# A change to a kernel

A Trainium2 kernel in raw Bass. Each change is traced through the code before it is run; then its result is given, and at the end why.

## The inputs

From the reference program:

~~~python
kernel_name = 'mk_xattn_ffn_d2_seqx_r4_f7cc3b'
~~~

The reference program's inputs, by name, type and shape:

~~~text
x: float32 [4, 512, 256]
ctx_1024: float32 [4, 512, 256]
mask_1x1xSxS_fk0: float32 [1, 1, 512, 512]
mask_Bx1x1xS_ff1: float32 [4, 1, 1, 512]
L0_xattn_wq1: float32 [256, 256]
L0_xattn_bq1: float32 [256]
L0_xattn_wk1: float32 [256, 256]
L0_xattn_bk1: float32 [256]
L0_xattn_wv1: float32 [256, 256]
L0_xattn_bv1: float32 [256]
L0_xattn_wo1: float32 [256, 256]
L0_xattn_bo1: float32 [256]
L0_xattn_wq2: float32 [256, 256]
L0_xattn_bq2: float32 [256]
L0_xattn_wk2: float32 [256, 256]
L0_xattn_bk2: float32 [256]
L0_xattn_wv2: float32 [256, 256]
L0_xattn_bv2: float32 [256]
L0_xattn_wo2: float32 [256, 256]
L0_xattn_bo2: float32 [256]
L0_xattn_w_ff1: float32 [256, 1024]
L0_xattn_b_ff1: float32 [1024]
L0_xattn_w_ff2: float32 [1024, 256]
L0_xattn_b_ff2: float32 [256]
L0_xattn_g1: float32 [256]
L0_xattn_be1: float32 [256]
L0_xattn_g2: float32 [256]
L0_xattn_be2: float32 [256]
L0_xattn_g3: float32 [256]
L0_xattn_be3: float32 [256]
L0_ffn_weight_q: int8 [256, 256]
L0_ffn_weight_scale: float32 [256]
L0_ffn_bias: float32 [256]
L1_xattn_wq_w: float32 [256, 256]
L1_xattn_wq_b: float32 [256]
L1_xattn_wk_w: float32 [256, 256]
L1_xattn_wk_b: float32 [256]
L1_xattn_wv_w: float32 [256, 256]
L1_xattn_wv_b: float32 [256]
L1_xattn_dense_w: float32 [256, 256]
L1_xattn_dense_b: float32 [256]
L1_ffn_router_w: float32 [16, 256]
L1_ffn_gate_up_w: float32 [16, 256, 512]
L1_ffn_down_w: float32 [16, 256, 256]
L1_ffn_shared_gate_w: float32 [512, 256]
L1_ffn_shared_up_w: float32 [512, 256]
L1_ffn_shared_down_w: float32 [256, 512]
~~~

## The kernel

This version passes the check below. Parts that the changes do not touch are left out, as marked.

~~~python
import itertools
from contextlib import ExitStack
import concourse.bass as bass
from concourse import mybir
ALU = mybir.AluOpType
ACT = mybir.ActivationFunctionType
AX = mybir.AxisListType
F32 = mybir.dt.float32
BF16 = mybir.dt.bfloat16
I8 = mybir.dt.int8
I32 = mybir.dt.int32
U32 = mybir.dt.uint32
B, S, D, H = 4, 512, 256, 16
DEPTH = D // H
P = 128
QT = S // P
KD = D // P
DFF = 1024
FT = DFF // P
NE, EH = 16, 256
# ... lines 21 to 36 left out
HT = SH // P
TOPK = 2
TILES = 2 * B * S // P + NE - 1
SLOTS = B * S
NOWHERE = 4.0 * SLOTS
EARLY_SHARED = 1
# ... lines 43 to 69 left out
def batch_order():
# ... lines 71 to 105 left out
    for n, first in enumerate(START):
# ... lines 107 to 195 left out
        if a == 2:
# ... lines 197 to 209 left out
            else:
# ... lines 211 to 214 left out
                for m, step in enumerate((2.25, 3.25, 4.5, 6)):
                    place(e + step, ("hid", 0, m))
# ... lines 217 to 262 left out
def jobs_read(kind, *at):
# ... lines 264 to 277 left out
    if kind == "hid":
# ... lines 279 to 302 left out
def build(nc, x, ctxT, am, amT, pmrow, pmcol, wqkv, wo, bqk, brow, bff1, wff1, wff2, wi8,
          routerT, gate_up, down, sgT, suT, sdT, out):
    t_scr = nc.dram_tensor("t_scr", [B, S, D], F32, kind="Internal").ap()
    tag_scr = nc.dram_tensor("tag_scr", [NE * SLOTS, 2], F32, kind="Internal").ap()
    stack_scr = nc.dram_tensor("stack_scr", [NB, 2, H, DEPTH, NPAIR, S], BF16, kind="Internal").ap()
    lasting = ExitStack()
    def held(name, shape, dt):
        return lasting.enter_context(nc.sbuf_tensor(name, shape, dt))
    cnt = held("cnt", [P, NE], F32)
    identf = held("identf", [P, P], F32)
    acc = held("acc", [P, TT, D], F32)
# ... lines 314 to 319 left out
    s_dn = mask0[:, QT:QT + 2, :].rearrange("p a (b n) -> p (a b) n", n=D)
    swish = mask0[:, QT + 2:QT + 4, :]
    with ExitStack() as phase:
        def sb(name, shape, dt):
            return phase.enter_context(nc.sbuf_tensor(name, shape, dt))
        def sbs(name, shape, dt, count=B):
            return [sb(f"{name}{p}", shape, dt) for p in range(count)]
        def sem(name):
            return phase.enter_context(nc.semaphore(name))
# ... lines 329 to 332 left out
        w_qkv = sb("w_qkv", [P, ATT, 3, KD, D], F32)
        w_o = sb("w_o", [P, ATT, KD, D], F32)
        w_i8 = sb("w_i8", [P, KD * D // 4], I32)
        w_i8b = sb("w_i8b", [P, KD, D], BF16)
        w_router = sb("w_router", [P, KD, NE], F32)
# ... lines 338 to 340 left out
        b_row = sb("b_row", [P, NROW, D], F32)
# ... lines 342 to 345 left out
        iota_e = sb("iota_e", [P, NE], F32)
        ones_b = sb("ones_b", [P, P], BF16)
        before = sb("before", [P, P], BF16)
        R = [acc[:, p * QT:(p + 1) * QT, :] for p in range(B)]
        T = sbs("T", [P, QT, D], F32)
# ... lines 351 to 359 left out
        hid = [ff_h[:, HT * p:HT * (p + 1), :] for p in range(EARLY_SHARED)]
# ... lines 361 to 381 left out
        lg = sb("lg", [P, QT, NE], F32)
# ... lines 383 to 385 left out
        sel = sbs("sel", [P, 2, QT, NE], F32, 2)
        both = sbs("both", [P, QT, NE], BF16, 2)
        ranks = sb("ranks", [P, QT, NE], F32)
        route = sbs("route1", [P, QT, 4], F32)
        slotf = sb("slotf", [P, QT, 2], F32)
        bank = [phase.enter_context(nc.psum_tensor(f"bank{i}", [P, 512], F32)) for i in range(8)]
        bankS, bankT, bankO, bankM = bank[0:NS], bank[NS:NS + NT], bank[NS + NT], bank[NS + NT + 1:]
# ... lines 393 to 448 left out
        EARLY, LATE = 2 * 16, 4 * 16
# ... lines 450 to 454 left out
        with nc.Block() as block:
            @block.sync
            def _(sp):
# ... lines 458 to 547 left out
                for kind, *at in ORDER:
# ... lines 549 to 568 left out
                    elif kind == "blank":
                        sp.wait_ge(consts_pool, 10)
                        sp.dma_start(tag_scr.rearrange("(p q) c -> p (q c)", p=P)
                                     .rearrange("p (q c) -> p q c", c=2 * KD * DEPTH),
                                     blank[:, :].unsqueeze(1)
                                     .broadcast_to([P, NE * SLOTS // P // (KD * DEPTH), 2 * KD * DEPTH]))\
# ... lines 575 to 589 left out
            def _(pool):
                pool.memset(identf[:, :], 0.0).then_inc(consts_pool, 1)
                pool.memset(identb[:, :], 0.0).then_inc(consts_pool, 1)
                pool.wait_ge(consts_pool, 2)
                for m in (identf, identb):
                    pool.affine_select(out=m[:, :], in_=m[:, :], compare_op=ALU.not_equal, fill=1.0, base=0,
                                       pattern=[[-1, P]], channel_multiplier=1).then_inc(consts_pool, 1)
                pool.iota(iota_e[:, :], [[1, NE]], base=0, channel_multiplier=0,
# ... lines 598 to 602 left out
                pool.affine_select(out=before[:, :], in_=ones_b[:, :], compare_op=ALU.is_gt, fill=0.0, base=0,
                                   pattern=[[1, P]], channel_multiplier=-1).then_inc(consts_pool, 1)
                pool.memset(blank[:, :], NOWHERE).then_inc(consts_pool, 1)
                pool.iota(tags[:, :, :, 0], [[P, TT], [0, 2]], base=0, channel_multiplier=1,
# ... lines 607 to 612 left out
                def root(p, i):
                    pool.wait_ge(ve_ready[p], i + 1)
                    pool.tensor_scalar(shift[p][:, :], mv[p][:, :, 0], -1.0, 0.0, ALU.mult, ALU.add)
# ... lines 616 to 618 left out
                    pool.tensor_tensor(shift[p][:, :], shift[p][:, :], rstd[p][:, :], ALU.mult)\
                        .then_inc(rstd_ready[p], 1)
                def cut(n, what, m):
# ... lines 622 to 626 left out
                    link(pool.tensor_scalar(s[:, 1, :], r, 1.0, 0.0, ALU.mult, ALU.add))
                    pool.tensor_tensor(s[:, 2, :], r, s[:, 1, :], ALU.subtract).then_inc(part_ready, 1)
                def minus(i):
# ... lines 630 to 633 left out
                    link(pool.tensor_scalar(MR[:, i % 2, 0, :], r, 1.0, 0.0, ALU.mult, ALU.add))
                    link(pool.tensor_tensor(r, r, MR[:, i % 2, 0, :], ALU.subtract))
                    link(pool.tensor_scalar(MR[:, i % 2, 1, :], r, 1.0, 0.0, ALU.mult, ALU.add))
                    pool.tensor_tensor(MR[:, i % 2, 2, :], r, MR[:, i % 2, 1, :], ALU.subtract)\
                        .then_inc(mr_ready, 1)
                def norm(p, t):
                    pool.wait_ge(hn_ready[p], 4)
                    if (p, t) == (0, 0):
                        pool.wait_ge(late_in, LATE)
                    link(pool.tensor_tensor(T[p][:, t, :], T[p][:, t, :], b_row[:, GAIN + 2, :], ALU.mult))
                    pool.tensor_tensor(T[p][:, t, :], T[p][:, t, :], b_row[:, BETA + 2, :], ALU.add)\
                        .then_inc(norm_ready, 1)
                def quantise(p):
                    pool.wait_ge(xrec_ready, p + 1)
                    for t in range(QT):
                        ins = pool.tensor_scalar(T[p][:, t, :], T[p][:, t, :], xrec[:, t:t + 1], MAGIC,
                                                 ALU.mult, ALU.add)
                    ins.then_inc(grid_ready, 1)
                def step_of(p):
                    pool.wait_ge(amax_ready, p + 1)
                    pool.tensor_scalar(xscale[p][:, :], amax[:, :], 1e-6, 1.0 / 127.0, ALU.max, ALU.mult)\
                        .then_inc(xscale_ready, 1)
                def masks(p, i, t):
                    if t == 0:
# ... lines 658 to 660 left out
                        link(pool.tensor_scalar(col, col, -1.0, 0.0, ALU.mult, ALU.add))
                    m = mb[p % 2][:, QT * i + t, :]
                    if i == 0:
                        link(pool.tensor_tensor(m, m, pm_row[:, :], ALU.mult))
                        ins = pool.tensor_scalar(m, m, 1.0, NEG, ALU.add, ALU.mult)
                        if t == QT - 1:
                            ins.then_inc(mask_ready[0], 1)
                    else:
                        link(pool.tensor_scalar(m, m, pm_col[p][:, t:t + 1], 1.0, ALU.mult, ALU.add))
                        pool.tensor_scalar(m, m, NEG, 0.0, ALU.mult, ALU.add).then_inc(mask_ready[1], 1)
                def affine(p, i, half):
                    if (p, i) == (0, 1):
                        pool.wait_ge(late_in, LATE)
                    pool.wait_ge(hn_ready[p], i + 1)
                    rows = R[p][:, 2 * half:2 * half + 2, :]
                    for op, row_of in ((ALU.mult, GAIN), (ALU.add, BETA)):
                        ins = pool.tensor_tensor(rows, rows, b_row[:, row_of + i - 1, :].unsqueeze(1)
                                                 .broadcast_to([P, 2, D]), op)
                        if op is ALU.mult:
# ... lines 680 to 682 left out
                def residual(p, i, half):
# ... lines 684 to 691 left out
                    ins = pool.tensor_tensor(rows, rows, b_row[:, row_of, :].unsqueeze(1)
                                             .broadcast_to([P, 2, D]), ALU.add)
                    if half:
                        ins.then_inc(res_ready[p], 1)
                def dispatch(p, t):
                    pool.wait_ge(route_ready[p], 1)
                    pool.wait_ge(blanked, 16)
                    for k in range(2):
                        pool.indirect_dma_start(tag_scr, bass.IndirectOffsetOnAxis(slot[:, p * QT + t, k:k + 1], 0),
# ... lines 701 to 723 left out
            def _(act):
                def read(name, dst, func=ACT.Identity, **kw):
# ... lines 726 to 730 left out
                def column(n, what, m):
# ... lines 732 to 735 left out
                    act.activation(parts[:, j % 2, 0, :], bankM[BANK[("col", n, what, m)]][:, :], ACT.Identity,
# ... lines 737 to 743 left out
                def normalise(p, i, t):
# ... lines 745 to 747 left out
                    ins = act.activation(dst[:, t, :], src[:, t, :], ACT.Identity,
# ... lines 749 to 773 left out
                for kind, *at in ORDER:
# ... lines 775 to 782 left out
                    elif kind == "round":
                        p = at[0]
                        act.wait_ge(clamped, p + 1)
                        act.activation(xq[p], T[p][:, :, :], ACT.Identity, bias=minus_magic[:, 0:1])\
# ... lines 787 to 811 left out
            def _(pe):
# ... lines 813 to 816 left out
                def turn(kind, src, *at):
                    kd = at[-1]
                    m = bank_free((kind, *at))
                    for t in range(QT):
                        ins = pe.transpose(m[:, t * P:(t + 1) * P], src[:, t, kd * P:(kd + 1) * P], identf[:, :])
# ... lines 822 to 829 left out
                def tokens(name, half, src, w, nk, which=(0, 1), ks=None):
                    b = bank_free(name)
                    for i in which:
                        t = 2 * half + i
                        for k in ks or range(nk):
                            ins = pe.matmul(b[:, i * D:(i + 1) * D], src[:, k, t * P:(t + 1) * P], w[:, k, :],
# ... lines 836 to 867 left out
                def score_t(u, j):
# ... lines 869 to 884 left out
                    if on_pe:
                        if g == 0:
                            pe.wait_ge(mask_ready[1], QT * n + kt + 1)
                        pe.matmul(bankT[e % NT][:, :], identf[:, :], mb[n % 2][:, QT + kt, :],
# ... lines 889 to 910 left out
                def maxima_turned(i):
                    m = score_bank("max", i)
                    pe.wait_ge(s_read, (i + 1) * HG * QT)
                    pe.transpose(m[0:HG * QT, 0:P], Mx[:, i % 2, :, :].rearrange("p h t -> p (h t)"),
                                 identf[:, :]).then_inc(max_full, 1)
                def output_turned(i):
                    m = score_bank("oT", i)
                    pe.wait_ge(o_read, i + 1)
                    for t in range(QT):
                        ins = pe.transpose(m[:, t * P:(t + 1) * P],
                                           oT[:, i % 2, t * P:(t + 1) * P], identf[:, :])
                    ins.then_inc(out_full, 1)
                pe.wait_ge(consts_pool, 9)
                for i in range(WARM):
                    pe.matmul(bankT[0][:, 0:P], identf[:, :], identf[:, :], start=True, stop=True)
                pe.wait_ge(early_in, EARLY)
                for kind, *at in ORDER:
# ... lines 928 to 944 left out
                    elif kind == "col":
                        n, what, m, kd = at
                        if n == B:
                            pe.wait_ge(late_in, LATE)
# ... lines 949 to 953 left out
                    elif kind == "out":
                        n, half, i = at
                        if n == 0 and half == 0:
                            pe.wait_ge(late_in, LATE)
# ... lines 958 to 973 left out
                    elif kind == "down":
                        read_done(pe, ("up", p, HT - 1))
                        tokens(("down", *at[0:2]), at[1], hid[p], s_dn, HT, (at[2],))
# ... lines 977 to 988 left out
                    elif kind == "logits":
                        read_done(pe, ("turn", p, NORMS - 1, KD - 1))
                        m = bank_free(("logits", p))
                        for t in range(QT):
                            for kd in range(KD):
                                ins = pe.matmul(m[:, t * NE:(t + 1) * NE], hT[p][:, kd, t * P:(t + 1) * P],
                                                w_router[:, kd, :], start=(kd == 0), stop=(kd == KD - 1))
                        ins.then_inc(m_full, 1)
                    elif kind == "rank":
                        m = bank_free(("rank", p))
                        pe.wait_ge(both_ready[p], 1)
                        for t in range(QT + 1):
                            for e in range(min(t + 1, QT)):
                                ins = pe.matmul(m[:, t * NE:(t + 1) * NE], (before if e == t else ones_b)[:, :],
# ... lines 1003 to 1005 left out
            def _(dve):
# ... lines 1007 to 1047 left out
                def first_mask():
                    dve.wait_ge(pm_in[0], 32)
                    link(dve.tensor_scalar(pm_row[:, :], pm_row[:, :], -1.0, None, ALU.mult))
                    dve.wait_ge(mask_in[0][0], 16)
                    for qt in range(QT):
                        m = mb[0][:, qt, :]
                        link(dve.tensor_tensor(m, m, pm_row[:, :], ALU.mult))
                        ins = dve.tensor_scalar(m, m, 1.0, NEG, ALU.add, ALU.mult)
# ... lines 1056 to 1071 left out
                def take_values(n, half):
# ... lines 1073 to 1077 left out
                    for i in range(2):
                        ins = dve.tensor_tensor(V[VALUES[n]][:, 2 * half + i, :, 0:DEPTH],
                                                m[:, i * D:(i + 1) * D].rearrange("p (h d) -> p h d", h=H),
# ... lines 1081 to 1114 left out
                def merge(i):
# ... lines 1116 to 1120 left out
                    ins = dve.tensor_tensor(o.rearrange("p t (h c) -> p t h c", h=HG), m[:, :, :, 0:DEPTH],
                                            rsum[:, i % 2, :, :].unsqueeze(3).broadcast_to([P, QT, HG, DEPTH]),
                                            ALU.mult)
# ... lines 1124 to 1135 left out
                def hidden(p, m):
# ... lines 1137 to 1139 left out
                    left(dve.tensor_tensor(hid[p][:, m, :], bank_of(("up", p, m))[:, :], e, ALU.mult), ("up", p, m))
                for kind, *at in ORDER:
# ... lines 1142 to 1165 left out
                    elif kind == "val":
                        take_values(*at)
                    elif kind == "add":
                        n, a = at[0], at[0] // B
                        dve.wait_ge(res_ready[p], RES[(0, 1, 5)[a]])
                        add("out", n, R[p], (R if a == 2 else T)[p], at[1])
                    elif kind == "ffadd":
                        dve.wait_ge(res_ready[p], RES[2])
                        add("ff2", p, R[p], T[p], at[1])
                    elif kind == "hid":
                        hidden(*at)
                    elif kind == "sadd":
                        dve.wait_ge(hn_ready[p], NORMS)
                        add("down", p, R[p], R[p], at[1])
                    elif kind == "i8turned":
                        m = bank_of(("i8T", p))
                        left(dve.tensor_copy(xqT[p].rearrange("p k s -> p (k s)"), m[:, :].bitcast(BF16)),
                             ("i8T", p))
                    elif kind == "i8add":
                        half = at[1]
                        m = bank_of(("i8", p, half))
                        for i in range(2):
                            t = 2 * half + i
                            ins = dve.scalar_tensor_tensor(out=T[p][:, t, :], in0=m[:, i * D:(i + 1) * D],
                                                           scalar=xscale[p][:, t:t + 1], in1=b_row[:, I8S, :],
                                                           op0=ALU.mult, op1=ALU.mult)
                        left(ins, ("i8", p, half))
                        read_done(dve, ("i8", p, half))
                        dve.wait_ge(res_ready[p], RES[4])
                        rows = slice(2 * half, 2 * half + 2)
                        link(dve.tensor_tensor(R[p][:, rows, :], T[p][:, rows, :], R[p][:, rows, :], ALU.add))
                    elif kind == "top":
                        m = bank_of(("logits", p))
                        left(dve.tensor_copy(lg[:, :, :].rearrange("p t e -> p (t e)"), m[:, 0:QT * NE]),
                             ("logits", p))
                        read_done(dve, ("logits", p))
                        if p:
                            dve.wait_ge(gate_sem[p - 1], 1)
                        else:
                            dve.wait_ge(consts_pool, 9)
                        for t in range(QT):
                            ins = dve.max(top[:, t, :], lg[:, t, :])
                        ins.then_inc(top_ready[p], 1)
                        dve.wait_ge(top_ready[p], 1)
                        for t in range(QT):
                            ins = dve.max_index(topi[:, t, :], top[:, t, :], lg[:, t, :])
                        link(ins)
                        link(dve.tensor_copy(route[p][:, :, 0:2], topi[:, :, 0:2]))
                        for t in range(QT):
                            for k in range(2):
                                ins = dve.tensor_scalar(sel[p % 2][:, k, t, :], iota_e[:, :], route[p][:, t, k:k + 1],
                                                        None, ALU.is_equal)
                        link(ins)
                        dve.tensor_tensor(both[p % 2][:, :, :], sel[p % 2][:, 0, :, :], sel[p % 2][:, 1, :, :],
                                          ALU.add).then_inc(both_ready[p], 1)
                    elif kind == "route":
                        dve.wait_ge(gate_sem[p], 1)
                        link(dve.tensor_scalar(gate_e[p][:, :, :], gate_e[p][:, :, :], 1.0, None, ALU.add))
                        dve.reciprocal(tags[:, p * QT:(p + 1) * QT, :, 1], gate_e[p][:, :, :])
                        m = bank_of(("rank", p))[:, 0:(QT + 1) * NE].rearrange("p (t e) -> p t e", e=NE)
                        link(dve.tensor_tensor(ranks[:, :, :], m[:, 0:QT, :],
                                               cnt[:, :].unsqueeze(1).broadcast_to([P, QT, NE]), ALU.add))
                        ins = dve.tensor_tensor(cnt[:, :], m[:, QT, :], cnt[:, :], ALU.add)
                        left(ins, ("rank", p))
                        read_done(dve, ("rank", p))
                        link(dve.tensor_tensor(sel[p % 2][:, :, :, :], sel[p % 2][:, :, :, :],
                                               ranks[:, :, :].unsqueeze(1).broadcast_to([P, 2, QT, NE]), ALU.mult))
                        link(dve.tensor_reduce(route[p][:, :, 2:4].rearrange("p t k -> p k t"), sel[p % 2][:, :, :, :],
                                               AX.X, ALU.add))
                        link(dve.scalar_tensor_tensor(out=slotf[:, :, :], in0=route[p][:, :, 0:2], scalar=float(SLOTS),
                                                      in1=route[p][:, :, 2:4], op0=ALU.mult, op1=ALU.add))
                        if p == 0:
                            dve.wait_ge(consts_pool, 11)
                        dve.tensor_copy(slot[:, p * QT:(p + 1) * QT, :], slotf[:, :, :]).then_inc(route_ready[p], 1)
    experts(nc, cnt, identf, acc, tags, slot, hT_last, s_gu, s_dn, swish, tagged, t_scr, tag_scr,
            gate_up, down, out)
def experts(nc, cnt, identf, acc, tags, slot, hT_last, s_gu, s_dn, sg, tagged, t_scr, tag_scr,
            gate_up, down, out):
    with ExitStack() as phase:
        def sb(name, shape, dt):
# ... lines 1246 to 1252 stand in the diff
        w_gu = sb("w_gu", [P, NE, KD, 2 * EH], F32)
        w_dn = sb("w_dn", [P, NE, EH // P, D], F32)
        tile_expert = sb("tile_expert", [1, TILES], I32)
        hid = sb("hid2", [P, 2, HT, S], F32)
        iota_t = sb("iota_t", [1, TILES], F32)
        iota_p = sb("iota_p", [P, 1], F32)
        ones_e = sb("ones_e", [P, NE], F32)
        ntile = sb("ntile", [P, NE], F32)
        end = sb("end", [P, NE], F32)
        past = sb("past", [1, TILES, NE], F32)
        texp = sb("texp", [1, TILES], F32)
        gone = sb("gone", [P, NE], F32)
        gone_tiles = sb("gone_tiles", [P, NE], F32)
        which = sb("which", [P, 1], F32)
        before_it = sb("before_it", [P, 1], F32)
        table_row = sb("table_row", [P, 1], U32)
        table = sb("table", [TILES, P, 2], F32)
        tag = sb("tag", [P, TILES], F32)
        gate = sb("gate", [P, TILES], F32)
        first_of = sb("first_of", [1, TILES], F32)
        landed = sb("landed", [1, TILES + 2], F32)
        landings = sb("landings", [1, TILES], I32)
        home = sb("home", [P, TILES], U32)
        token = sb("token", [P, TILES], U32)
# ... lines 1277 to 1284 stand in the diff
        consts = sem("consts")
        row_ready = sem("row_ready")
        table_in = sem("table_in")
        table_turned = sem("table_turned")
        token_ready = sem("token_ready")
        up_full = sem("up_full")
        sg_done = sem("sg_done")
        hid_done = sem("hid_done")
        y_full = sem("y_full")
        y_read = sem("y_read")
        chain2 = sem("chain2")
        xr_in = [sem(f"xr_in{i}") for i in range(ROWS_SEM)]
        xT_full = sem("xT_full")
        xT_read = sem("xT_read")
# ... lines 1299 to 1306 stand in the diff
        rows_out = sem("rows_out")
        landings_ready = sem("landings_ready")
        apart = sem("apart")
        tokens_of = t_scr.rearrange("b s n -> (b s) n")
        table_of = tag_scr.rearrange("(r q) c -> r (q c)", q=P)
        sums = out.rearrange("b s n -> (b s) n")
# ... lines 1313 to 1318 stand in the diff
                o = out.rearrange("b (t p) n -> b p t n", p=P)
                for b in range(B):
                    if b >= EARLY_SHARED:
                        sp.wait_ge(y_read, (b - EARLY_SHARED + 1) * QT)
# ... lines 1323 to 1336 stand in the diff
                          allow_small_or_imprecise_dtypes=True).then_inc(consts, 1)
# ... lines 1338 to 1344 stand in the diff
                        pool.indirect_dma_start(tag_scr, bass.IndirectOffsetOnAxis(slot[:, t, k:k + 1], 0),
                                                tags[:, t, k, :], None).then_inc(tagged, 16)
                pool.wait_ge(consts, 4)
                pool.wait_ge(row_ready, 1)
                pool.wait_ge(tagged, 32 * TT)
                pool.indirect_dma_start(table[:, :, :].rearrange("s p c -> s (p c)"), None, table_of,
                                        bass.IndirectOffsetOnAxis(table_row[0:TILES, 0:1], 0),
                                        bounds_check=NE * SLOTS // P - 1, oob_is_err=False).then_inc(table_in, 16)
                pool.wait_ge(token_ready, 1)
                def rows(s):
                    if s >= ROWS_SEM:
                        pool.wait_ge(xr_in[s % ROWS_SEM], 16 * (s // ROWS_SEM))
                    if s >= NX:
                        pool.wait_ge(xT_full, s - NX + 1)
                    pool.indirect_dma_start(xr[:, s % NX, :], None, tokens_of,
                                            bass.IndirectOffsetOnAxis(token[:, s:s + 1], 0)).then_inc(xr_in[s % ROWS_SEM], 16)
                for s in range(NX):
                    rows(s)
                pool.wait_ge(rows_out, 16 * B)
                for s in range(TILES):
                    if s:
                        pool.wait_ge(apart, s)
                    pool.wait_ge(yt_read, s + 1)
                    pool.indirect_dma_start(sums, bass.IndirectOffsetOnAxis(home[:, s:s + 1], 0),
                                            yt[:, s % NY, :], None, bounds_check=SLOTS - 1, oob_is_err=False,
                                            compute_op=ALU.add).then_inc(sum_out[s % NY], 16)
                    if s % 2 == 0 and NX + s // 2 < TILES:
                        rows(NX + s // 2)
            @block.scalar
            def _(act):
                for n in range(LATE * HT):
                    act.wait_ge(up_full, n + 1)
# ... lines 1377 to 1394 stand in the diff
                def down_products(c):
                    pe.wait_ge(hid_done, HT * (c + 1))
                    for t in range(QT):
                        n = c * QT + t
                        if n >= 4:
                            pe.wait_ge(y_read, n - 3)
                        if n == 2 * QT - 1:
                            pe.wait_ge(token_ready, 1)
                        for k in range(HT):
                            ins = pe.matmul(bank[4 + n % 4][:, 0:D], hid[:, c % 2, k, t * P:(t + 1) * P],
                                            s_dn[:, k, :], start=(k == 0), stop=(k == HT - 1))
                        ins.then_inc(y_full, 1)
                def turn_table():
                    pe.wait_ge(table_in, 16)
                    pe.wait_ge(y_read, QT)
                    for i in range(2):
                        ins = pe.transpose(bank[7][:, i * TILES:(i + 1) * TILES], table[:, :, i],
                                           identf[0:TILES, 0:TILES])
                    ins.then_inc(table_turned, 1)
                for c in range(LATE):
                    for m in range(HT):
                        n = c * HT + m
                        if n >= 2:
                            pe.wait_ge(hid_done, n - 1)
                        for i in range(2):
                            for k in range(KD):
                                ins = pe.matmul(bank[(n % 2) * 2 + i][:, :], s_gu[:, i, k, m * P:(m + 1) * P],
                                                hT_last[c][:, k, :], start=(k == 0), stop=(k == KD - 1))
                        ins.then_inc(up_full, 1)
                        if c and m == 0:
                            down_products(c - 1)
                        if c == 1 and m == 1:
                            turn_table()
                def turn_rows(s):
                    pe.wait_ge(xr_in[s % ROWS_SEM], 16 * (s // ROWS_SEM + 1))
                    if s >= 2:
                        pe.wait_ge(xT_read, s - 1)
                    for k in range(KD):
# ... lines 1433 to 1461 stand in the diff
                pe.wait_ge(hid_done, LATE * HT - 1)
                turn_rows(0)
                turn_rows(1)
# ... lines 1465 to 1471 stand in the diff
                    if s + 2 < TILES:
# ... lines 1473 to 1482 stand in the diff
                def link(ins):
                    links[0] += 1
                    ins.then_inc(chain2, 1)
                    dve.wait_ge(chain2, links[0])
                def places():
                    link(dve.memset(ones_e[:, :], 1.0))
                    link(dve.tensor_scalar(ntile[:, :], cnt[:, :], 1.0 / P, (P - 1.0) / (2 * P), ALU.mult, ALU.add))
                    link(dve.tensor_scalar(ntile[:, :], ntile[:, :], MAGIC, None, ALU.add))
                    link(dve.tensor_scalar(ntile[:, :], ntile[:, :], -MAGIC, None, ALU.add))
                    link(dve.tensor_tensor_scan(end[:, :], ones_e[:, :], ntile[:, :], 0.0, ALU.mult, ALU.add))
                    dve.wait_ge(consts, 2)
                    link(dve.tensor_scalar(gone[:, :], end[:, :], iota_p[:, 0:1], None, ALU.is_le))
                    dve.tensor_reduce(which[:, :], gone[:, :], AX.X, ALU.add)
                    link(dve.tensor_tensor(gone_tiles[:, :], gone[:, :], ntile[:, :], ALU.mult))
                    link(dve.tensor_reduce(before_it[:, :], gone_tiles[:, :], AX.X, ALU.add))
                    link(dve.scalar_tensor_tensor(out=which[:, :], in0=which[:, :], scalar=float(SLOTS // P),
                                                  in1=iota_p[:, :], op0=ALU.mult, op1=ALU.add))
                    dve.tensor_tensor(table_row[:, :], which[:, :], before_it[:, :], ALU.subtract).then_inc(row_ready, 1)
                def tile_experts():
                    link(dve.tensor_tensor(past[:, :, :], iota_t[0:1, :].unsqueeze(2).broadcast_to([1, TILES, NE]),
                                           end[0:1, :].unsqueeze(1).broadcast_to([1, TILES, NE]), ALU.is_ge))
                    link(dve.tensor_reduce(texp[:, :], past[:, :, :], AX.X, ALU.add))
                    link(dve.tensor_scalar(texp[:, :], texp[:, :], NE - 1.0, None, ALU.min))
                    link(dve.tensor_copy(tile_expert[:, :], texp[:, :]))
                    dve.wait_ge(consts, 4)
                    link(dve.tensor_tensor(first_of[:, 1:TILES], texp[:, 1:TILES], texp[:, 0:TILES - 1], ALU.not_equal))
                    link(dve.scalar_tensor_tensor(out=first_of[:, 1:TILES], in0=first_of[:, 1:TILES], scalar=16.0,
                                                  in1=landed[:, 1:TILES], op0=ALU.mult, op1=ALU.add))
                    dve.tensor_copy(landings[:, 1:TILES], first_of[:, 1:TILES]).then_inc(landings_ready, 1)
                def addresses():
                    dve.wait_ge(table_turned, 1)
                    dve.tensor_copy(gate[:, :], bank[7][:, TILES:2 * TILES])
                    link(dve.tensor_copy(tag[:, :], bank[7][:, 0:TILES]))
                    dve.tensor_copy(home[:, :], tag[:, :])
                    dve.tensor_scalar(token[:, :], tag[:, :], SLOTS - 1.0, None, ALU.min).then_inc(token_ready, 1)
                def add_shared(c):
                    for t in range(QT):
                        n = c * QT + t
                        r = EARLY_SHARED * QT + n
                        dve.wait_ge(y_full, n + 1)
                        dve.tensor_tensor(acc[:, r, :], bank[4 + n % 4][:, 0:D], acc[:, r, :], ALU.add)\
                            .then_inc(y_read, 1)
                places()
                for c in range(LATE):
                    for m in range(HT):
                        n = c * HT + m
                        dve.wait_ge(sg_done, n + 1)
                        dve.tensor_tensor(hid[:, c % 2, m, :], bank[(n % 2) * 2 + 1][:, :], sg[:, n % 2, :],
                                          ALU.mult).then_inc(hid_done, 1)
                        if n == 0:
                            tile_experts()
                        if c and m == 0:
                            add_shared(c - 1)
                        if c == 1 and m == 1:
                            addresses()
                def read_rows(s):
                    dve.wait_ge(xT_full, s + 1)
                    if s >= 3:
                        dve.wait_ge(gu_full, s - 2)
                    dve.tensor_copy(xT[:, s % 3, :, :].rearrange("p k n -> p (k n)"),
                                    bank[s % 2][:, 0:D]).then_inc(xT_read, 1)
                read_rows(0)
                read_rows(1)
                add_shared(LATE - 1)
# ... lines 1547 to 1562 stand in the diff
    from concourse.bass_utils import run_bass_kernel_spmd as run
    t = {k: np.asarray(v) for k, v in inputs.items()}
    L0, L1 = "L0_xattn_", "L1_xattn_"
    def chunks(w):
        return w.reshape(-1, P, w.shape[1]).transpose(1, 0, 2)
    qkv = [[t[L0 + f"w{c}{n}"] for c in "qkv"] for n in (1, 2)] + [[t[L1 + f"w{c}_w"].T for c in "qkv"]]
    wqkv = np.concatenate([chunks(w) for ws in qkv for w in ws], axis=1)
    wo = np.concatenate([chunks(w) for w in (t[L0 + "wo1"], t[L0 + "wo2"], t[L1 + "dense_w"].T)], axis=1)
    bqk = np.concatenate([t[n].reshape(KD, P).T for n in (
        L0 + "bq1", L0 + "bk1", L0 + "bq2", L0 + "bk2", L1 + "wq_b", L1 + "wk_b")], axis=1)
    brow = np.stack([t[n] for n in (
        L0 + "bv1", L0 + "bv2", L1 + "wv_b", L0 + "bo1", L0 + "bo2", L1 + "dense_b", L0 + "b_ff2",
        L0 + "g1", L0 + "g2", L0 + "g3", L0 + "be1", L0 + "be2", L0 + "be3",
        "L0_ffn_weight_scale", "L0_ffn_bias")])
    pm = t["mask_Bx1x1xS_ff1"].reshape(B, S)
    arrays = {
        "x": t["x"], "ctxT": t["ctx_1024"].transpose(0, 2, 1),
        "am": t["mask_1x1xSxS_fk0"].reshape(S, S), "amT": t["mask_1x1xSxS_fk0"].reshape(S, S).T,
        "pmrow": pm, "pmcol": pm.reshape(B, QT, P).transpose(0, 2, 1),
        "wqkv": wqkv, "wo": wo, "bqk": bqk, "brow": brow, "bff1": t[L0 + "b_ff1"].reshape(FT, P).T,
        "wff1": t[L0 + "w_ff1"], "wff2": t[L0 + "w_ff2"], "wi8": np.ascontiguousarray(t["L0_ffn_weight_q"].T).view(np.int32),
        "routerT": t["L1_ffn_router_w"].T, "gate_up": t["L1_ffn_gate_up_w"], "down": t["L1_ffn_down_w"],
        "sgT": t["L1_ffn_shared_gate_w"].T, "suT": t["L1_ffn_shared_up_w"].T, "sdT": t["L1_ffn_shared_down_w"].T,
    }
    arrays = {f"in_{k}": np.ascontiguousarray(v) for k, v in arrays.items()}
    nc = bacc.Bacc("TRN2", target_bir_lowering=False, num_devices=1)
    args = [nc.dram_tensor(k, a.shape, mybir.dt.from_np(a.dtype), kind="ExternalInput").ap()
            for k, a in arrays.items()]
    args.append(nc.dram_tensor("out_0", (B, S, D), F32, kind="ExternalOutput").ap())
    build(nc, *args)
    return run(nc, [arrays], core_ids=[0]).results[0]["out_0"]
~~~

## The check

Each version is built for the chip and then run in the instruction-level simulator with its race detector on. The run must end, and the outputs must be finite and agree with the reference within bounds. A version can fail by a data race, a semaphore race, a deadlock, NaN or inf, wrong values, a read of memory that it has not written, or a refusal by the build. The simulator fills memory that was never written with NaN and refuses most reads of bytes that still belong to an earlier tile.

## Change 1, to the kernel above

~~~diff
--- before.py
+++ after.py
@@ -1246,7 +1246,7 @@
             return phase.enter_context(nc.sbuf_tensor(name, shape, dt))
         def sem(name):
             return phase.enter_context(nc.semaphore(name))
-        NX = 30
+        NX = 33
         ROWS_SEM = 8
         NY = 4
         LATE = B - EARLY_SHARED
@@ -1277,8 +1277,7 @@
         xr = sb("xr", [P, NX, D], F32)
         xT = sb("xT", [P, 3, KD, P], F32)
         sgt = sb("sgt", [P, 2, EH], F32)
-        ht = sb("ht", [P, 2, EH], F32)
-        hTt = sb("hTt", [P, 2, EH // P, P], F32)
+        ht = sb("ht", [P, 2, EH // P, P], F32)
         yt = sb("yt", [P, NY, D], F32)
         bank = [phase.enter_context(nc.psum_tensor(f"ebank{i}", [P, 512], F32)) for i in range(8)]
         w_in = sem("w_in")
@@ -1299,8 +1298,6 @@
         gu_full = sem("gu_full")
         sg_ready = sem("sg_ready")
         h_ready = sem("h_ready")
-        hT_full = sem("hT_full")
-        hT_read = sem("hT_read")
         yt_full = sem("yt_full")
         yt_read = sem("yt_read")
         sum_out = [sem(f"sum_out{i}") for i in range(NY)]
@@ -1313,6 +1310,8 @@
         with nc.Block() as block:
             @block.sync
             def _(sp):
+                for i in range(NY):
+                    sp.sem_inc(sum_out[i], 16)
                 for n in range(NE):
                     sp.dma_start(w_gu[:, n, :, :], gate_up[n].rearrange("(k p) n -> p k n", p=P)).then_inc(w_in, 16)
                     sp.dma_start(w_dn[:, n, :, :], down[n].rearrange("(k p) n -> p k n", p=P)).then_inc(w_in, 16)
@@ -1323,14 +1322,11 @@
                     sp.dma_start(o[b], acc[:, b * QT:(b + 1) * QT, :]).then_inc(rows_out, 16)
                 sp.wait_ge(landings_ready, 1)
                 for s in range(1, TILES):
-                    last = sum_out[(s - 1) % NY]
-                    if s <= NY:
-                        sp.wait_ge(last, 16)
-                    else:
-                        sp.wait_ge(last, sp.value_load(landings[0:1, s:s + 1], min_val=16, max_val=8 * TILES))
+                    sp.wait_ge(sum_out[(s - 1) % NY],
+                               sp.value_load(landings[0:1, s:s + 1], min_val=16, max_val=8 * TILES))
                     sp.sem_inc(apart, 1)
                 for i in range(NY):
-                    sp.wait_ge(sum_out[i], 16 * ((TILES + NY - 1 - i) // NY))
+                    sp.wait_ge(sum_out[i], 16 + 16 * ((TILES + NY - 1 - i) // NY))
             @block.gpsimd
             def _(pool):
                 pool.iota(iota_t[:, :], [[1, TILES]], base=0, channel_multiplier=0,
@@ -1338,7 +1334,7 @@
                 pool.iota(iota_p[:, :], [[0, 1]], base=0, channel_multiplier=1,
                           allow_small_or_imprecise_dtypes=True).then_inc(consts, 1)
                 pool.memset(table[:, :, :], NOWHERE).then_inc(consts, 1)
-                pool.iota(landed[0:1, 1:TILES + 2], [[16, (TILES + 1) // NY], [0, NY]], base=0, channel_multiplier=0,
+                pool.iota(landed[0:1, 1:TILES + 2], [[16, (TILES + 1) // NY], [0, NY]], base=16, channel_multiplier=0,
                           allow_small_or_imprecise_dtypes=True).then_inc(consts, 1)
                 for t in range(TT - QT, TT):
                     for k in range(2):
@@ -1377,18 +1373,18 @@
                     if n >= 2:
                         act.wait_ge(hid_done, n - 1)
                     act.activation(sg[:, n % 2, :], bank[(n % 2) * 2][:, :], ACT.Silu).then_inc(sg_done, 1)
-                for s in range(TILES + 2):
+                for s in range(TILES + 1):
                     if s < TILES:
                         act.wait_ge(gu_full, s + 1)
                         if s >= 2:
                             act.wait_ge(h_ready, s - 1)
                         act.activation(sgt[:, s % 2, :], bank[2 + s % 2][:, 0:EH], ACT.Silu).then_inc(sg_ready, 1)
-                    if s >= 2:
-                        n = s - 2
+                    if s >= 1:
+                        n = s - 1
                         act.wait_ge(yt_full, n + 1)
                         if n >= NY:
-                            act.wait_ge(sum_out[n % NY], 16 * (n // NY))
-                        act.activation(yt[:, n % NY, :], bank[6 + n % 2][:, 0:D], ACT.Identity,
+                            act.wait_ge(sum_out[n % NY], 16 + 16 * (n // NY))
+                        act.activation(yt[:, n % NY, :], bank[4 + n % 4][:, 0:D], ACT.Identity,
                                        scale=gate[:, n:n + 1]).then_inc(yt_read, 1)
             @block.tensor
             def _(pe):
@@ -1433,29 +1429,22 @@
                         ins = pe.transpose(bank[s % 2][:, k * P:(k + 1) * P], xr[:, s % NX, k * P:(k + 1) * P],
                                            identf[:, :])
                     ins.then_inc(xT_full, 1)
-                def turn_hidden(s):
-                    pe.wait_ge(h_ready, s + 1)
-                    if s >= 2:
-                        pe.wait_ge(hT_read, s - 1)
-                    for k in range(EH // P):
-                        ins = pe.transpose(bank[4 + s % 2][:, k * P:(k + 1) * P], ht[:, s % 2, k * P:(k + 1) * P],
-                                           identf[:, :])
-                    ins.then_inc(hT_full, 1)
                 def gate_up_product(s, e):
                     pe.wait_ge(xT_read, s + 1)
                     if s >= 2:
                         pe.wait_ge(h_ready, s - 1)
-                    for k in range(KD):
-                        ins = pe.matmul(bank[2 + s % 2][:, :], xT[:, s % 3, k, :],
-                                        w_gu[:, bass.ds(e, 1), k, :].rearrange("p a n -> p (a n)"),
-                                        start=(k == 0), stop=(k == KD - 1))
+                    for m in range(2 * EH // P):
+                        for k in range(KD):
+                            ins = pe.matmul(bank[2 + s % 2][:, m * P:(m + 1) * P],
+                                            w_gu[:, bass.ds(e, 1), k, m * P:(m + 1) * P].rearrange("p a n -> p (a n)"),
+                                            xT[:, s % 3, k, :], start=(k == 0), stop=(k == KD - 1))
                     ins.then_inc(gu_full, 1)
                 def down_product(s, e):
-                    pe.wait_ge(hT_read, s + 1)
-                    if s >= 2:
-                        pe.wait_ge(yt_read, s - 1)
+                    pe.wait_ge(h_ready, s + 1)
+                    if s >= 4:
+                        pe.wait_ge(yt_read, s - 3)
                     for k in range(EH // P):
-                        ins = pe.matmul(bank[6 + s % 2][:, 0:D], hTt[:, s % 2, k, :],
+                        ins = pe.matmul(bank[4 + s % 4][:, 0:D], ht[:, s % 2, k, :],
                                         w_dn[:, bass.ds(e, 1), k, :].rearrange("p a n -> p (a n)"),
                                         start=(k == 0), stop=(k == EH // P - 1))
                     ins.then_inc(yt_full, 1)
@@ -1465,7 +1454,7 @@
                 down_products(LATE - 1)
                 pe.wait_ge(w_in, 32 * NE)
                 expert = []
-                for s in range(TILES + 2):
+                for s in range(TILES + 1):
                     if s < TILES:
                         expert.append(pe.value_load(tile_expert[0:1, s:s + 1], min_val=0, max_val=NE - 1))
                         gate_up_product(s, expert[s])
@@ -1473,10 +1462,8 @@
                         turn_rows(s + 2)
                     if s == 1:
                         pe.wait_ge(y_read, LATE * QT)
-                    if 0 <= s - 1 < TILES:
-                        turn_hidden(s - 1)
-                    if s >= 2:
-                        down_product(s - 2, expert[s - 2])
+                    if s >= 1:
+                        down_product(s - 1, expert[s - 1])
             @block.vector
             def _(dve):
                 links = [0]
@@ -1547,16 +1534,11 @@
                 for s in range(TILES):
                     dve.wait_ge(sg_ready, s + 1)
                     if s >= 2:
-                        dve.wait_ge(hT_full, s - 1)
-                    dve.tensor_tensor(ht[:, s % 2, :], bank[2 + s % 2][:, EH:2 * EH], sgt[:, s % 2, :],
-                                      ALU.mult).then_inc(h_ready, 1)
+                        dve.wait_ge(yt_full, s - 1)
+                    dve.tensor_tensor(ht[:, s % 2, :, :].rearrange("p k n -> p (k n)"), bank[2 + s % 2][:, EH:2 * EH],
+                                      sgt[:, s % 2, :], ALU.mult).then_inc(h_ready, 1)
                     if s + 2 < TILES:
                         read_rows(s + 2)
-                    dve.wait_ge(hT_full, s + 1)
-                    if s >= 2:
-                        dve.wait_ge(yt_full, s - 1)
-                    dve.tensor_copy(hTt[:, s % 2, :, :].rearrange("p k n -> p (k n)"),
-                                    bank[4 + s % 2][:, 0:EH]).then_inc(hT_read, 1)
 def kernel(**inputs):
     import numpy as np
     import concourse.bacc as bacc
~~~

### Trace

1. The hunks, in order.
 - `NX` goes from 30 to 33, which touches the `xr` slots and `rows`.
 - `ht` becomes `[P, 2, EH // P, P]` and `hTt` goes.
 - Semaphores `hT_full` and `hT_read` go.
 - SP adds 16 to each `sum_out[i]` at its start.
 - SP's waits for trips 1 to 46 all use `landings`, and the final waits gain 16.
 - `landed` gets base 16.
 - ScalarE runs TILES + 1 trips, reads bank `4 + n % 4` one trip behind, and adds 16 to its `sum_out` wait.
 - TensorE drops `turn_hidden`, makes weights stationary in `gate_up_product`, and `down_product` reads `ht` and writes bank `4 + s % 4`.
 - TensorE's loop is one trip shorter.
 - VectorE writes `ht` in its new shape, gated by `yt_full`, and its copy into `hTt` goes.

2. Space. `xr` grows by 3 * 256 * 4 = 3072 bytes and `hTt` returns 2048, so the net is +1024 bytes per partition.
 - Expert phase: `w_gu` 65536, `w_dn` 32768, `hid2` 16384 (HT = 4), `xr` 33792, `xT` 3072, `sgt` 2048, `ht` 2048, `yt` 4096, `table` 1024, `past` 3008. The small ones take about 2224. Sum: 166000.
 - Lasting: `cnt` 64, `identf` 512, `acc` 16384, giving 182960.
 - Lines 314 to 319 are left out. Inferred from use: `hT_last` 3 * 4096 = 12288, `mask0` 8 * 512 * 4 = 16384 with `s_gu` in its first four rows (8192 bytes, the exact fit), `tags` 256, `slot` 128.
 - Total: 212016, against the roughly 208 KiB = 212992 that the Trainium skill's SBUF page leaves usable. About 976 bytes remain before padding. It fits, but the held part is inferred.

3. Is the transposed gate/up product right? `matmul` gives lhsT.T @ rhs. With lhsT = `w_gu[:, e, k, m*P:(m+1)*P]` and rhs = `xT[:, s % 3, k, :]`, the result is [128 features, 128 tokens], contracted over chunk k of D.
 - m = 0, 1 fill columns 0..255 (gate) and m = 2, 3 fill 256..511 (up). That is 512 fp32, one bank.
 - Four groups share the bank, each with `start=(k == 0)`. Group m ends before m+1 starts, so clearing the bits of finished groups changes no data, as the Trainium skill's PSUM page says that only bits are cleared. Closed.

4. The element product. `sgt` holds silu of columns 0..255, and the up half is 256..511. Element (k, n) of `ht` is feature 128k + partition for token n, in both factors. `down_product` uses `ht[:, s % 2, k, :]` as [features, tokens] against `w_dn[:, e, k, :]`, giving [tokens, D]. No transpose is needed, and `gate[:, n:n + 1]` still scales tokens per partition. VectorE takes one PSUM and one SBUF input: legal.
 The register offset now sits on the stationary operand of an fp32 matmul. The operand is contiguous, its partitions come from dim 0, and its 128 columns are within the array. Nothing printed forbids it.

5. Who guards `ht[s % 2]`? At s = 2 VectorE waits `yt_full >= 1`, so down(0) has finished reading slot 0. At s = 46 it waits 45, so down(44) is done. `down_product(s)` waits `h_ready >= s + 1`. Closed.

6. Banks 4 to 7. down(0) comes after `pe.wait_ge(y_read, LATE * QT)` = 12 at s = 1, so all shared down outputs have been read. Bank 7 also held the turned table. VectorE reads it in `addresses()`, and TensorE waits `token_ready` at n = 7 of `down_products`. down(4) waits `yt_read >= 1` (tile 0 read from bank 4), and down(46) waits 43 (tile 42, bank 6). ScalarE reads bank `4 + n % 4` after `yt_full >= n + 1`. No two engines meet in a bank.

7. Banks 2 and 3: gate_up(s) waits `h_ready >= s - 1`, so tile s-2 was read by VectorE after ScalarE's `sg_ready`. gate_up(1) writes bank 3, last used by shared trip 11, and `down_products(2)` waited `hid_done >= 12`. Closed.

8. Could the shorter pipeline cycle? TensorE trip s runs gate_up(s), turn_rows(s+2), down(s-1).
 - Trip 0: gate_up(0), turn_rows(2) on `xT_read >= 1`.
 - Trip 1: gate_up(1), turn_rows(3), down(0) on `h_ready >= 1`, which ScalarE trip 0 and VectorE trip 0 supply.
 - ScalarE trip 1 issues silu(1), then waits `yt_full >= 1`.
 - Middle trip 20: gate_up needs `xT_read >= 21`, given by VectorE's read_rows(20) in its trip 18, which needs `yt_full >= 17`, from TensorE trip 17. It also needs turn_rows(20), from trip 18. Earlier trips only.
 - Last: trip 46 does gate_up(46) and down(45), and trip 47 does down(46). ScalarE trip 47 reads tile 46.
 No cycle. `read_rows(s)` still waits `gu_full >= s - 2`, freeing its `xT` slot.

9. `xr` with 33 slots: `rows(33)` follows scatter 0 and waits `xT_full >= 1` for slot 0. The last extra load is `rows(46)` at s = 26. turn_rows(33) in TensorE trip 31 needs only scatter 0 issued, and turn_rows(46) in trip 44 needs scatter 26. ROWS_SEM waits stay: rows(33) waits `xr_in[1] >= 64`, so row 25 landed. Closed.

10. `sum_out` counts. `landings[s]` = 16 + 16 * ((s-1) // 4), plus 16 when the expert changes.
 - s = 1: 16 for the same expert (met by SP's own add), 32 for a change (scatter 0 landed).
 - s = 5: 32 or 48, meaning scatter 0 or scatter 4.
 - s = 46: 192 or 208.
 The largest is 208, under 8 * 47 = 376, and the smallest is 16 = `min_val`. Final waits are 208, 208, 208, 192 for 12, 12, 12, 11 scatters plus the first 16. ScalarE at n = 4 waits 32: scatter 0 landed. At n = 46 it waits 16 + 176 = 192, which is scatters 2 to 42 on index 2. All agree.

11. Can the wrong increment meet a wait? SP adds to `sum_out` before issuing its DMAs. GpSimd's first scatter follows `rows_out >= 16 * B`, raised by those DMAs, so the add precedes scatter 0. Scatter 4 needs `yt_read >= 5`, whose activation waited `sum_out[0] >= 32`, so no two scatters in flight share a semaphore.
 The Trainium skill's DMA page says that a DMA semaphore must be 0 at first DMA use. Here it is 16. Every wait includes that 16, and the value remains a multiple of 16. A checker enforcing the rule literally would object, and the printed lines do not decide it.

12. Early scatters may now overlap: scatter 1 beside scatter 0 when both belong to one expert. A token picks an expert at most once, so the rows are distinct, and padding rows are out of bounds and dropped. When scatter 2 starts a new expert it waits only for scatter 1. Does that cover scatter 0? The same DMA page states that on SWDGE all 16 engines post, each with a strongly ordered write landing after that engine's earlier writes. A full count for scatter 1 therefore implies that scatter 0 landed.
 `landings[1..4]` are newly read. VectorE writes `landings[:, 1:TILES]`, and SP waits `landings_ready`, so they are written. Closed.

13. Weighing. The riskiest new access is the early overlap of accumulating scatters, closed by `landings` on expert change and distinct rows within an expert. Residual doubts are the inferred space total, the preloaded DMA semaphore and the register-addressed stationary operand. None becomes a fault in the printed lines. The version is forecast to pass.

Verdict before the run: it passes the check (chance of passing: 77 in 100).

### Result

The version was refused by the build.

~~~text
AssertionError: a register-held lhsT / LDWEIGHTS address is not supported with float32 operands
  line 1240, in build: experts(nc, cnt, identf, acc, tags, slot, hT_last, s_gu, s_dn, swish, tagged, t_scr, tag_scr,
  line 1389, in experts: @block.tensor
  line 1460, in _: gate_up_product(s, expert[s])
  line 1438, in gate_up_product: ins = pe.matmul(bank[2 + s % 2][:, m * P:(m + 1) * P],
~~~

## Trying a fix

The message refuses a register-held `lhsT` on float32 operands, raised for `gate_up_product(s, expert[s])`. There `e` comes from `pe.value_load`. Change 1 swapped the operands, so `w_gu[:, bass.ds(e, 1), ...]` became stationary; before, it was the moving `rhs`, as `w_dn` still is in `down_product`. Step 4 saw this operand and let it through. A repair must give the weights a fixed address while keeping the transposed product. `s_gu`, indexed `[:, i, k, ...]`, likely holds two slots of `[KD, 2 * EH]`, and its shared products are over once `sg_done` reaches 12. VectorE can copy the chosen expert into `s_gu[:, s % 2]` inside `read_rows(s)`, ahead of the increment of `xT_read` that TensorE already awaits. That needs neither new space nor a new semaphore, only a wait for `w_in`.

~~~diff
--- before.py
+++ after.py
@@ -1437,5 +1437,5 @@
                         for k in range(KD):
                             ins = pe.matmul(bank[2 + s % 2][:, m * P:(m + 1) * P],
-                                            w_gu[:, bass.ds(e, 1), k, m * P:(m + 1) * P].rearrange("p a n -> p (a n)"),
+                                            s_gu[:, s % 2, k, m * P:(m + 1) * P],
                                             xT[:, s % 3, k, :], start=(k == 0), stop=(k == KD - 1))
                     ins.then_inc(gu_full, 1)
@@ -1524,4 +1524,8 @@
                             addresses()
                 def read_rows(s):
+                    e = dve.value_load(tile_expert[0:1, s:s + 1], min_val=0, max_val=NE - 1)
+                    for k in range(KD):
+                        dve.tensor_copy(s_gu[:, s % 2, k, :],
+                                        w_gu[:, bass.ds(e, 1), k, :].rearrange("p a n -> p (a n)"))
                     dve.wait_ge(xT_full, s + 1)
                     if s >= 3:
@@ -1529,4 +1533,5 @@
                     dve.tensor_copy(xT[:, s % 3, :, :].rearrange("p k n -> p (k n)"),
                                     bank[s % 2][:, 0:D]).then_inc(xT_read, 1)
+                dve.wait_ge(w_in, 32 * NE)
                 read_rows(0)
                 read_rows(1)
~~~

Every stationary address is now fixed. `read_rows(s)` for s from 2 on follows the wait `sg_ready >= s - 1`, so gate_up(s-2) has left its slot; the next one waits `xT_read >= s + 1`, after the copies. `tile_expert` is complete through `link`. The wait for `w_in` depends on no later work. Remaining risks are the inferred shape of `s_gu`, VectorE's register-addressed reads and the preloaded `sum_out`. The space total does not change. A pass is more likely than not. Chance of passing: 77 in 100.

The patched version stopped with an error in the simulator.

~~~text
RuntimeError: Attempt to update semaphore #232 sum_out0 in software dma but it must start at 0 and instead its value is 16
~~~

### A second try, on top of the first

The run shows the first fault gone: the build finished, and a fault that it hid now appears. The simulator refuses a software DMA update of `sum_out0`, which must start at 0 and holds 16. SP runs `sp.sem_inc(sum_out[i], 16)` before it issues the DMAs counted by `rows_out`; GpSimd waits for them before scatter 0, so the scatter always finds 16. Step 11 raised this rule and left it open. The repair must let only scatters raise `sum_out[0]` to `sum_out[3]`, and take the same 16 out of every count: `base` of `landed`, ScalarE's wait and SP's final waits. SP's first four waits would then have 0 as the value for an unchanged expert, which orders nothing and lies below `min_val=16`. The fixed 16 used for `s <= NY` before change 1 is the proven form.

~~~diff
--- before.py
+++ after.py
@@ -1311,6 +1311,4 @@
             @block.sync
             def _(sp):
-                for i in range(NY):
-                    sp.sem_inc(sum_out[i], 16)
                 for n in range(NE):
                     sp.dma_start(w_gu[:, n, :, :], gate_up[n].rearrange("(k p) n -> p k n", p=P)).then_inc(w_in, 16)
@@ -1323,9 +1321,12 @@
                 sp.wait_ge(landings_ready, 1)
                 for s in range(1, TILES):
-                    sp.wait_ge(sum_out[(s - 1) % NY],
-                               sp.value_load(landings[0:1, s:s + 1], min_val=16, max_val=8 * TILES))
+                    last = sum_out[(s - 1) % NY]
+                    if s <= NY:
+                        sp.wait_ge(last, 16)
+                    else:
+                        sp.wait_ge(last, sp.value_load(landings[0:1, s:s + 1], min_val=16, max_val=8 * TILES))
                     sp.sem_inc(apart, 1)
                 for i in range(NY):
-                    sp.wait_ge(sum_out[i], 16 + 16 * ((TILES + NY - 1 - i) // NY))
+                    sp.wait_ge(sum_out[i], 16 * ((TILES + NY - 1 - i) // NY))
             @block.gpsimd
             def _(pool):
@@ -1335,5 +1336,5 @@
                           allow_small_or_imprecise_dtypes=True).then_inc(consts, 1)
                 pool.memset(table[:, :, :], NOWHERE).then_inc(consts, 1)
-                pool.iota(landed[0:1, 1:TILES + 2], [[16, (TILES + 1) // NY], [0, NY]], base=16, channel_multiplier=0,
+                pool.iota(landed[0:1, 1:TILES + 2], [[16, (TILES + 1) // NY], [0, NY]], base=0, channel_multiplier=0,
                           allow_small_or_imprecise_dtypes=True).then_inc(consts, 1)
                 for t in range(TT - QT, TT):
@@ -1384,5 +1385,5 @@
                         act.wait_ge(yt_full, n + 1)
                         if n >= NY:
-                            act.wait_ge(sum_out[n % NY], 16 + 16 * (n // NY))
+                            act.wait_ge(sum_out[n % NY], 16 * (n // NY))
                         act.activation(yt[:, n % NY, :], bank[4 + n % 4][:, 0:D], ACT.Identity,
                                        scale=gate[:, n:n + 1]).then_inc(yt_read, 1)
~~~

All four semaphores now start at 0 and rise only by scatters. Final waits become 192, 192, 192 and 176 for 12, 12, 12 and 11 scatters; SP's trip 5 waits 16 or 32, trip 46 waits 176 or 192, and ScalarE at n = 4 waits 16. No count exceeds what earlier scatters supply. The patch adds no access. What remains is the expert loop past its first trips, not yet simulated, above all the later weight copies into `s_gu`; a pass is likely. Chance of passing: 86 in 100.

The patched version passed the check.

The run confirms that both refusals are gone and that the counts agree in the simulator; the patched version was not run on a chip. The patch cures both faults and keeps the transposed product. It gives up the early overlap of the first scatters and adds two VectorE copies per tile. The slot size of `s_gu` rested on left-out lines. The argument `e` of `gate_up_product` is now unused.

## Why change 1 failed

Two rules decide the case. The first made the refusal on record; the second made the stop that the first patched version met in the simulator. The build takes a float32 stationary operand only at a fixed address; that rule comes from its own message. Before the change `xT[:, s % 3, k, :]` was stationary and the register-addressed slice was moving, which protected these lines.

The second rule is on the Trainium skill's DMA page: a semaphore used by a DMA must be 0 at its first DMA use. Before the change only the scatters raised `sum_out`.

On a chip. The build refuses this version, so no program exists and nothing reaches a chip.

The trace in hindsight. Step 4 went wrong. It found the right place, "The register offset now sits on the stationary operand of an fp32 matmul", and then closed it with "Nothing printed forbids it". Contiguity, the partition dimension and 128 columns were tested. Whether an F32 stationary operand may have a register-held address was assumed, and silence was taken as permission.

The printed code gave a warning rather than a proof: both register-addressed matmuls before the change put the F32 weights second, as the moving operand. The swap made a new operand form that needed its own support.

Step 11 held the second rule in its own words, that the semaphore must be 0 and "Here it is 16", yet left it as a doubt. Agreement of the counts does not answer a rule about the starting value. Step 13 then weighed both doubts and said that none became a fault.

Step 3's algebra holds, and step 2's sum of 212016 bytes recounts correctly, with its inferred part. The build stopped this version before any wait ran. The waits of steps 5 to 9 ran in the patched version, where most of step 10's counts are 16 lower and step 12's early overlap is gone, so the run does not test that overlap.

To carry over. When a change gives a float32 matmul a new `lhsT`, as a swap of the operands does, check whether its address is held in a register, as with `bass.ds` of a value from `value_load`. This build refuses that form, while it accepts a register-held address on the moving operand. When a change preloads a semaphore, check that no software DMA, such as GpSimd's scatters, increments it: it has to be 0 at its first software DMA update, however well the counts agree.
